# A change to a kernel

A Trainium2 kernel in raw Bass. Each change is traced through the code before it is run; then its result is given, and at the end why.

## The kernel

This version passes the check below. Parts that the changes do not touch are left out, as marked.

~~~python
from contextlib import ExitStack
import concourse.bass as bass
import numpy as np
from concourse import mybir
ALU = mybir.AluOpType
ACT = mybir.ActivationFunctionType
F32 = mybir.dt.float32
F32R = mybir.dt.float32r
AX_X = mybir.AxisListType.X
P = 128
B, NQ, DIM = 2, 64, 256
TOK = B * NQ
NCTX, CTX = 1024, 512
KT = DIM // P
CT = CTX // P
# ... lines 16 to 18 left out
PAIRS = H0 // 2
HA = 4
F, E = 1024, 8
FT = F // P
H1, DH1 = 16, 16
DIN, DST, NH, HD = 512, 128, 8, 64
CONV, TAPS = DIN + 2 * DST, 4
CHT = CONV // P
PAD = NQ + TAPS - 1
POOL, SD, RETDIM = 50, 64, 16
QUARTERS = [(hf, k) for hf in range(2) for k in range(KT)]
XM = [(part, hf, k) for hf in range(2) for part in range(2) for k in range(KT)]
# ... lines 31 to 36 stand in the diff
         + ["f2b"] + [f"f2e{e}" for e in range(E)] + ["xat", "mb1", "mb2", "mb3"]
         + [f"m1e{e}" for e in range(E)] + [f"m2e{e}" for e in range(E)])
SPLIT = [u for u in UNITS if u[:3] in ("f1e", "f2b", "f2e", "m1e", "m2e")]
RELEASE = {u: n + 1 for n, u in enumerate([u for u in UNITS if u not in SPLIT])}
HALF, SLOTS = UNIT // 2, 4
MOE0 = 2 * SPLIT.index("m1e0")
def half_of(u, n):
    return 2 * SPLIT.index(u) + n
def _made_by(maker_of, p):
    maker = maker_of(p)
# ... lines 47 to 59 stand in the diff
    return half_used(p - SLOTS)
def hi_done(p):
# ... lines 62 to 68 stand in the diff
        e = -1 if u == "f2b" else int(u[3:])
        return "y_ps", e + 2 if u[0] == "f" else E + 2 + e + 1
    return "w_used", 1 + sum(1 for q in range(p) if not (SPLIT[q // 2][1] == "2" and q % 2))
NR, NA, NB, NC = 4, 5, 3, 4
ROWS_OF = [(jp, kh) for jp in range(2) for kh in range(2)]
SELF_BANK = ((4, 7), (5, 6))
CONST = {}
COLS = {}
VECS = {}
def _lay(table, items):
    at = 0
    for name, n in items:
        table[name] = (at, at + n)
        at += n
    return at
NCONST = _lay(CONST, [("ident", P), ("neghalf", 1), ("ones", P), ("same", P), ("causal", P), ("tie", P), ("neg", P),
# ... lines 85 to 88 left out
NVECS = _lay(VECS, [("ln_scale", DIM), ("ln_bias", DIM), ("ln_g", DIM), ("ln_b", DIM), ("bo", DIM),
                    ("qk_gamma", 2 * DH0), ("gate_b2", E), ("nv", DH0), ("b_proj", DIM), ("norm_w", DIM),
# ... lines 91 to 93 left out
N_RSQRT, RSQRT_K, RSQRT_Q, RSQRT_PAIR = 10, 3, 4, 7
# ... lines 95 to 100 left out
STAGE = (0, 1, 2, 3, 0, 1, 4, 0, 1, 4, 0, 5, 1, 4, 0, 5)
QK_SET = (2, 1, 3, 2, 3, 2, 3, 3)
QK_AFTER = {j: 1 + max(i for i in range(j) if QK_SET[i] == QK_SET[j]) for j in range(3, PAIRS)}
LATE_KEYS = {r: r - 4 for r in range(4, 4 + PAIRS)}
def plan_places():
    last, plan = {}, []
    def put(unit, place, after=None):
# ... lines 108 to 114 stand in the diff
        last[place] = unit
        plan.append((unit, place, need))
    for unit, place in zip(UNITS[:7], (0, 1, 2, 3, 2, 0, 1)):
        put(unit, place)
        if unit in ("wout", "att"):
            plan[-1][2].append(("ql_sb", PAIRS + (PAIRS // 2 if unit == "wout" else PAIRS)))
    cycle = list(range(NR, NR + NA + NB))
    units = UNITS[UNITS.index("f1b"):]
    freed = units.index("xat") + 1 + len(cycle)
    for n, unit in enumerate(units[:freed]):
        place = cycle[n % len(cycle)]
        put(unit, place, after="wout" if n < len(cycle) else None)
    for n in range(NC):
        put(units[freed + n], NR + NA + NB + n, after="xat")
    for n, unit in enumerate(units[freed + NC:]):
# ... lines 130 to 132 left out
PLACE = {unit: place for unit, place, _ in PLAN}
LANDED = {unit: 16 * sum(1 for _, q, _ in PLAN[:n + 1] if q == place) for n, (unit, place, _) in enumerate(PLAN)}
def bc(ap, axis, n):
    shape = list(ap.shape)
    shape.insert(axis, n)
    return ap.unsqueeze(axis).to_broadcast(shape)
def cut(base, at, *free):
    n = 1
    for f in free:
        n *= f
    ap = base[:, at:at + n]
    if len(free) == 1:
        return ap
    axes = "abcd"[:len(free)]
    return ap.rearrange(f"p ({' '.join(axes)}) -> p {' '.join(axes)}", **dict(zip(axes, free)))
ONCE = {
# ... lines 149 to 153 left out
    "scalar_made": [
        "sqk_ready", "qr_sb", "sqq_ready", "qTA_sb", "kTA_sb", "simA_exp", "ptA_sb", "gT_sb", "xat_dup", "k1_sb", "rb_sb", "expA", "xbc_sbA", "dte",
# ... lines 156 to 162 left out
def perceiver_kernel(nc, x_in, ctx_in, ctxT_in, units_in, const_in, cols_in, vecs_in, rows_in, gate_in, out):
    with ExitStack() as stack:
# ... lines 165 to 167 left out
        def ev(name):
            if name not in names:
                names[name] = stack.enter_context(nc.semaphore(name))
            return names[name]
# ... lines 172 to 175 left out
        def tick(name):
            kind = next(k for k, results in ONCE.items() if name in results)
            ticked[kind].append(name)
            assert ticked[kind] == ONCE[kind][:len(ticked[kind])], "ONCE is not in the program's order"
            return ev(kind), 1
# ... lines 181 to 191 left out
        with ExitStack() as pairs:
            acts = pairs.enter_context(nc.sbuf_tensor("acts", [P, 3 * UNIT], F32R))
        scr = sb("scr", 3 * UNIT)
        with ExitStack() as pairs:
            WH, WL23, WL01 = [pairs.enter_context(nc.sbuf_tensor(name, [P, n, HALF], F32R))
                              for name, n in (("w_hi", SLOTS), ("w_lo23", 2), ("w_lo01", 2))]
        fixed = sb("fixed", NR * UNIT)
        pbuf = sb("pbuf", 4 * 1152)
        work = sb("work", PAIRS * TOK)
# ... lines 201 to 207 left out
        xT = sb("xT", KT, TOK)
        vsb = sb("vsb", DIM)
        small = sb("small", 320)
        def c_(name):
            return const[:, CONST[name][0]:CONST[name][1]]
        def p_(name):
            return cols[:, COLS[name][0]:COLS[name][1]]
        def v_(name):
            return vecs[:, VECS[name][0]:VECS[name][1]]
# ... lines 217 to 224 left out
        ident = c_("ident")
        cw = p_("conv_w").rearrange("p (t k) -> p t k", t=CHT)
        W = [stack.enter_context(nc.psum_tensor(f"W{n}", [P, 1024], F32)) for n in range(4)]
        def bank(n):
            return W[n // 2][:, 512 * (n % 2):512 * (n % 2) + 512]
        st6, mv = cut(small, 0, 6), cut(small, 6, 2)
        ve, rstd = cut(small, 8, 1), cut(small, 9, 1)
        ve2, rstd2 = cut(small, 300, 2), cut(small, 302, 2)
        mx = cut(small, 10, 2)
        zs = cut(small, 12, 2)
        stat = cut(small, 16, ROWT, 2)
        null_s = cut(small, 48, B * PAIRS)
        negm = cut(small, 64, B * PAIRS)
        rinv0, w_null = cut(small, 80, ROWT), cut(small, 96, ROWT)
# ... lines 239 to 245 stand in the diff
        z1s, rinv1 = cut(small, 224, B * PAIRS), cut(small, 240, B * PAIRS)
        dta, dtm, dtn, dte = (cut(small, 256 + 8 * n, NH) for n in range(4))
        dt, expA, dtA, dtAn = (cut(small, 128 + 8 * n, NH) for n in range(4))
        dneg, cums = cut(small, 160, NH), cut(small, 168, NH)
        scz, sct, score, msum, mtrue, cnt, rm = (cut(small, 288 + n, 1) for n in range(7))
        lmax, zsum, zrec = (cut(small, 297 + n, 1) for n in range(3))
        rl, req, mask = (cut(small, 176 + 8 * n, E) for n in range(3))
        rmax, rsel, rneg, rz, gate = (cut(small, 304 + n, 1) for n in range(5))
        hmask = cut(small, 310, 2)
        top = scr[:, UNIT:]
        op = [cut(top, 1024 * n, CT, 4, NQ) for n in range(2)]
        oT0 = cut(top, 2048, PAIRS, TOK)
        probs0 = cut(pbuf, 0, 2, NCTX)
        stage = [cut(top, 3072, CHUNK), cut(pbuf, 2048, CHUNK)] \
            + [cut(fixed, PLACE["wv0"] * UNIT + n * CHUNK, CHUNK) for n in range(2)] \
            + [cut(pbuf, 3072, CHUNK), cut(work, 0, CHUNK)]
        QF = cut(work, 0, PAIRS, TOK)
        NVL = cut(vsb, 0, 2, DH0)
        DW = [cut(hn, P * n, 2, NQ) for n in range(2)]
        gatew = cut(pbuf, 4096, KT, DIM)
        KN, QR, QKT = cut(scr, 0, DIM), cut(scr, 256, DIM), cut(scr, 512, 4, TOK)
        PA, VSW = cut(scr, 1024, HA, NQ), cut(scr, 1280, DIM)
        SA, PTA, SQ = cut(scr, 1536, HA, NQ), cut(scr, 1792, HA // 2, TOK), cut(scr, 2304, 2, DIM)
        XS = [cut(acts, UNIT * n, E, KT, TOK) for n in range(2)]
# ... lines 270 to 275 stand in the diff
        def w_slot(part, p):
            n = p % SLOTS
            return WH[:, n, :] if part == 0 else (WL01[:, n, :] if n < 2 else WL23[:, n - 2, :])
        def half_in(p):
            return unit(SPLIT[p // 2])[:, (p % 2) * HALF:(p % 2 + 1) * HALF]
        QZ = cut(scr, 0, 4, B, 2, NQ)
        WDUP = cut(scr, 2048, KT, 2, 4, P)
        PT1 = [cut(scr, 2048 + 1152 * n, 9, TOK) for n in range(2)]
        SELF, K1 = cut(scr, 4352, B, PAIRS, NQ), cut(scr, 5376, 4, TOK)
        PV = cut(ctxmem, (NB + NC) * UNIT, ROWT, P)
        RSEL, RB, OT1 = cut(work, 0, ROWT, 32), cut(work, 512, KT, TOK), cut(work, 768, KT, TOK)
        probs1 = cut(pbuf, 0, 4, 1152)
        XP, C1 = cut(scr, 0, CHT, B, PAD), cut(scr, 832, CHT, TOK)
        XC, TH = cut(scr, 1600, CHT, TOK), cut(scr, 2368, CHT * TOK)
        ZS, ZT, ZW = cut(scr, 3136, DIN), cut(scr, 3648, DIN), cut(scr, 4160, DIN)
        DTX, Y2, GM = cut(scr, 4672, DIN), cut(scr, 5184, DIN), cut(scr, 5696, TOK)
        DX = cut(scr, 0, DIN)
        EX, MT = cut(pbuf, 0, NH, TOK), cut(pbuf, 1024, NH, TOK)
        YA, YGT, YSQ = cut(pbuf, 2048, DIN), cut(pbuf, 2560, 4, TOK), cut(scr, 3648, DIN)
        PQ, KM, VM = cut(pbuf, 3072, 2, TOK), cut(pbuf, 3328, TOK), cut(pbuf, 3456, DIM)
        SCB, SCT, CMP, CMP2, KEEP, KEEPS = (cut(pbuf, 3712 + P * n, P) for n in range(6))
        LG, PEN, PM, PMT = (cut(work, P * n, P) for n in range(4))
        RET, RETT = cut(work, 512, DIM), cut(work, 768, KT, TOK)
# ... lines 299 to 306 left out
        def q_raw(j):
            at = PLACE["wq" if j < PAIRS // 2 else "wk0"] * UNIT + (j % (PAIRS // 2)) * CT * P
            return cut(fixed, at, CT, 2, NQ)
# ... lines 310 to 314 left out
        def chunk_in(n):
            return (ev(f"first_chunk{n}"), 16) if n < 4 else (ev(f"chunk{STAGE[n]}"), 16 * STAGE[4:n + 1].count(STAGE[n]))
# ... lines 317 to 323 left out
        def f32(ap):
            return ap.bitcast(F32)
        block = stack.enter_context(nc.Block())
        @block.sync
        def _(sync):
            sync.dma_start(x[:, :], x_in).then_inc(ev("x_in"), 16)
            first = CONST["ones"][0]
            sync.dma_start(const[:, 0:first], const_in[:, 0:first]).then_inc(ev("const_in"), 16)
            def load(n):
                name, place, waits = PLAN[n]
                for sem, count in waits:
                    sync.wait_ge(ev(sem), count)
# ... lines 336 to 338 left out
            def load_keys(half, done):
                part = slice(half * HALF, (half + 1) * HALF)
# ... lines 341 to 350 left out
            for n in range(3, len(PLAN)):
                load(n)
                if PLAN[n][0] == "f2e0":
                    for b in range(B):
                        for jp, kh in ROWS_OF:
                            at = 64 * jp + 32 * kh
                            src = ctxT_in[b, 0:DIM, kh * 512:(kh + 1) * 512].rearrange("(m j p) k -> j p m k", j=2, p=32)
                            sync.dma_start(KEYS[at:at + 32, b], src[jp]).then_inc(ev("ctxT_in"), 16)
# ... lines 359 to 367 left out
        def _(pool):
            def load_chunk(n):
                before = [m for m in range(n) if STAGE[m] == STAGE[n]]
                if before:
                    pool.wait_ge(ev("ctx_lo"), before[-1] + 1)
                if STAGE[n] == 5 and not before:
                    pool.wait_ge(ev("qp_ps"), PAIRS)
                pool.dma_start(stage_of(n), chunk_src(n)).then_inc(chunk_in(n)[0], 16)
            def keep_w(part, p):
                if part == 0:
                    u = SPLIT[p // 2]
                    pool.wait_ge(ev(f"place{PLACE[u]}"), LANDED[u])
# ... lines 380 to 389 stand in the diff
                src, dst, wide = {RSQRT_K: (ssq[:, 0:HA], rqk[:, 0:HA], HA), RSQRT_Q: (ssq[:, HA:], rqk[:, HA:], HA),
                                  RSQRT_PAIR: (ve2, rstd2, 2)}.get(n, (ve, rstd, 1))
                pool.tensor_tensor(dst, src, c_("neghalf").to_broadcast([P, wide]), ALU.pow)\
                    .then_inc(ev("rstd_ready"), 1)
                if n == 0:
                    pool.dma_start(cols[:, :], cols_in).then_inc(ev("cols_in"), 16)
                    for k in range(4, CHUNKS):
                        load_chunk(k)
                        if k == 7:
# ... lines 399 to 407 stand in the diff
                            .then_inc(ev("pads_zero"), 1)
                    for p in range(MOE0, MOE0 + SLOTS):
                        keep_w(0, p)
# ... lines 411 to 419 stand in the diff
            def keep_xT(ps):
                turned[0] += 1
                act.wait_ge(ev("xT_ps"), turned[0])
                act.copy(xT[:, :, :], ps[:, 0:DIM].rearrange("p (k t) -> p k t", k=KT)).then_inc(ev("xT_sb"), 1)
            def keep_w_hi(u, halves=(0, 1)):
                for p in [half_of(u, n) for n in halves]:
                    act.wait_ge(ev(f"place{PLACE[u]}"), LANDED[u])
                    act.wait_ge(ev(slot_free(p)[0]), slot_free(p)[1])
                    act.copy(w_slot(0, p), half_in(p)).then_inc(ev(hi_done(p)[0]), 1)
            def hidden(n, func):
                for hf in range(2):
                    if hf == 0:
                        act.wait_ge(ev("pre_ps"), n + 1)
                    else:
                        last = half_used(half_of(("f1e", "m1e")[n] + str(E - 1), 1))
                        act.wait_ge(ev(last[0]), last[1])
                    act.activation(U[:, hf * 512:(hf + 1) * 512], bank(4 + hf), func).then_inc(ev("u_ready"), 1)
                for hf in range(2):
                    act.wait_ge(ev("uT_ps"), 2 * n + hf + 1)
                    act.copy(UTS[0][:, 4 * hf:4 * hf + 4, :], bank(6 + hf).rearrange("p (t m) -> p t m", t=4))\
                        .then_inc(ev("uh_sb"), 1)
            def keep_hi(n):
# ... lines 442 to 446 left out
                act.copy(chunk_of(n, 0), stage_of(n)).then_inc(ev("ctx_hi"), 1)
# ... lines 448 to 450 left out
            act.mul(QF[:, 0:4], bank(6).rearrange("p (j t) -> p j t", j=4), DH0 ** -0.5).then_inc(ev("qf_sbA"), 1)
            def keep_q(j):
                act.wait_ge(ev("qp_ps"), j + 1)
                act.copy(q_raw(j), q_keys(j, 1)).then_inc(ev("q_raw"), 1)
                act.copy(q_split(0, j), q_keys(j, 0)).then_inc(ev("qh_sb"), 1)
            def keep_first_q():
                act.wait_ge(ev("qp_ps"), 1)
                act.copy(q_split(0, 0), q_keys(0, 0)).then_inc(ev("qh_sb"), 1)
# ... lines 459 to 461 left out
                act.copy(q_raw(0), q_keys(0, 1)).then_inc(ev("q_raw"), 1)
            def keep_q_hi(j):
                act.wait_ge(ev("sim_done"), j + 1)
                act.wait_ge(ev("q_raw"), j + 1)
                act.copy(q_split(0, j), q_raw(j)).then_inc(ev("qh_sb"), 1)
            def keep_probs_hi(r):
                for c in range(2):
                    act.wait_ge(ev("pt_ps"), 2 * r + c + 1)
                    act.copy(PT[0][:, 4 * c:4 * c + 4, (r % 2) * P:(r % 2 + 1) * P],
                             bank(4 + c).rearrange("p (t m) -> p t m", t=4)).then_inc(ev("ph_sb"), 1)
            def keep_op(g):
                for c in range(CT):
# ... lines 474 to 478 left out
                    act.copy(op[g % 2][:, c], bank67("op_sb", CT * g + c)[:, 0:2 * P].rearrange("p (h q) -> p h q", h=4))\
                        .then_inc(ev("op_sb"), 1)
            def softmax0(r):
# ... lines 482 to 489 left out
                act.mul(probs0[:, r % 2, :], probs0[:, r % 2, :], rinv0[:, r:r + 1]).then_inc(ev("probs_ready"), 1)
# ... lines 491 to 515 left out
            act.copy(QR, bank(3)[:, 0:DIM]).then_inc(*tick("qr_sb"))
            act.activation(SQ[:, 1], bank(3)[:, 0:DIM], ACT.Square).then_inc(*tick("sqq_ready"))
            act.wait_ge(*made("vA_ps"))
            act.copy(vsb[:, :], bank(6)[:, 0:DIM])
            act.copy(VSW, bank(7)[:, 0:DIM]).then_inc(ev("v_sb"), 1)
            act.wait_ge(*made("qTA_ps"))
            act.copy(QKT[:, 0:2], bank(4)[:, 0:DIM].rearrange("p (t m) -> p t m", t=2)).then_inc(*tick("qTA_sb"))
            act.wait_ge(*made("kTA_ps"))
            act.copy(QKT[:, 2:4], bank(5)[:, 0:DIM].rearrange("p (t m) -> p t m", t=2)).then_inc(*tick("kTA_sb"))
            act.wait_ge(*made("simA_max"))
            act.activation(SA, SA, ACT.Exp, scale=DH0 ** -0.5).then_inc(*tick("simA_exp"))
            keep_w_hi("f1e0", [0])
            act.wait_ge(*made("ptA_ps"))
            act.copy(PTA, bank(5)[:, 0:DIM].rearrange("p (t m) -> p t m", t=2)).then_inc(*tick("ptA_sb"))
            keep_xT(bank(0))
            keep_w_hi("f1e0", [1])
            keep_xT(bank(0))
            keep_w_hi("f1e1", [0])
            act.wait_ge(*made("gh_ps"))
            act.wait_ge(ev("cols_in"), 16)
            for o in range(KT):
# ... lines 537 to 552 stand in the diff
                keep_w_hi(f"f2e{e}")
            act.wait_ge(ev(f"place{PLACE['xat']}"), LANDED["xat"])
            for k in range(KT):
                w = unit("xat")[:, k * 768:k * 768 + 512].rearrange("p (j d) -> p j d", d=32)
                ins = act.copy(WDUP[:, k].rearrange("p n m (j u d) -> p (n m j) u d", j=2, u=2), bc(w, 2, 2))
            ins.then_inc(*tick("xat_dup"))
            act.activation(z1[:, 0, 0:1], c_("neghalf"), ACT.Exp)
            keep_xT(bank(4))
            act.wait_ge(*made("k1_ps"))
            act.copy(K1, bank(7).rearrange("p (m t) -> p m t", m=4)).then_inc(*tick("k1_sb"))
            def keep_own(b, jp):
# ... lines 564 to 567 left out
                act.copy(SELF[:, b].rearrange("p (m j) q -> p m j q", j=2)[:, :, jp, :],
# ... lines 569 to 573 left out
            for r in range(ROWT + 2):
                if r >= 2:
                    q = r - 2
                    for n, (t, bk) in enumerate(((0, 4), (6, 7))):
# ... lines 578 to 580 left out
                        act.copy(PT1[q % 2][:, t:t + 3, :], bank(bk)[:, 0:3 * P].rearrange("p (t m) -> p t m", t=3))\
                            .then_inc(ev("pt1_sbA"), 1)
                if r < ROWT:
# ... lines 584 to 594 left out
                    if r == 0:
                        act.wait_ge(*made("v1_ps"))
                        act.copy(vsb[:, :], bank(4)[:, 0:DIM]).then_inc(ev("v_sb"), 1)
                        keep_own(1, 0)
            act.wait_ge(*made("rb_ps"))
            act.copy(RB, bank(1)[:, 0:DIM].rearrange("p (i t) -> p i t", i=KT)).then_inc(*tick("rb_sb"))
            act.activation(expA, v_("A_log"), ACT.Exp).then_inc(*tick("expA"))
            keep_xT(bank(0))
            act.wait_ge(*made("xbc_ps"))
            act.copy(XP[:, 4:6, :, TAPS - 1:], bank(3)[:, 0:2 * TOK].rearrange("p (t b q) -> p t b q", t=2, b=B))\
# ... lines 605 to 619 left out
            act.copy(cums, bank(5)[:, 0:NH]).then_inc(*tick("cums"))
            act.wait_ge(*made("cums"))
            for h in range(NH):
                ex = act.activation(EX[:, h, :], W[1][:, h * TOK:(h + 1) * TOK], ACT.Exp, bias=cums[:, h:h + 1])
            ex.then_inc(*tick("ex_ready"))
            act.wait_ge(*made("G_ps"))
            act.mul(GM, bank(6)[:, 0:TOK], 0.25).then_inc(*tick("gm_ready"))
# ... lines 627 to 630 left out
            act.copy(PQ[0:SD], bank(2)[0:SD, 0:2 * TOK].rearrange("p (n t) -> p n t", n=2)).then_inc(*tick("pq_sb"))
# ... lines 632 to 634 left out
            act.copy(KM[0:SD, :], bank(3)[0:SD, 0:TOK]).then_inc(*tick("km_sb"))
            act.wait_ge(*made("vm_ps"))
            act.copy(VM, bank(4)[:, 0:DIM]).then_inc(*tick("vm_sb"))
# ... lines 638 to 640 left out
            act.copy(PMT, bank(0)[:, 0:P]).then_inc(*tick("pmT_sb"))
            act.wait_ge(*made("retT_ps"))
            act.copy(RETT, bank(3)[:, 0:DIM].rearrange("p (k t) -> p k t", k=KT)).then_inc(*tick("retT_sb"))
# ... lines 644 to 647 left out
            act.copy(HNS[0], hn[:, :]).then_inc(*tick("hn_hi"))
# ... lines 649 to 651 left out
            act.copy(MASKT[0:E, :], bank(0)[0:E, 0:TOK]).then_inc(*tick("maskT_sb"))
            for n, (hf, k) in enumerate(QUARTERS):
                act.wait_ge(ev("xm_ps"), XM_AT[0][n] + 1)
                act.copy(XS[0][:, 4 * hf:4 * hf + 4, k, :], bank(XM_BANK[XM_AT[0][n]]).rearrange("p (e t) -> p e t", e=4))\
                    .then_inc(ev("xh_sb"), 1)
            for e in range(2, E):
                keep_w_hi(f"m1e{e}")
            keep_w_hi("m2e0")
            hidden(1, ACT.Gelu)
            for e in range(1, E):
                keep_w_hi(f"m2e{e}")
        @block.vector
        def _(dve):
            steps, asked, given = [0], [0], [0]
            def step(ins):
                steps[0] += 1
                ins.then_inc(ev("vector_step"), 1)
                dve.wait_ge(ev("vector_step"), steps[0])
            def rsqrt(ins, meanwhile=None):
                asked[0] += 1
                ins.then_inc(ev("var_ready"), 1)
# ... lines 673 to 675 left out
            def twice_normed(v, eps):
                return dve.tensor_scalar(v, mv[:, 1:2], 1.0 + eps, eps * eps, ALU.mult, ALU.add)
            def moments(src):
                step(dve.bn_stats(st6, src))
                step(dve.bn_aggr(mv, st6))
            def norm(src, dst, eps):
                moments(src)
                rsqrt(dve.tensor_scalar(ve, mv[:, 1:2], eps, None, ALU.add))
                return dve.tensor_scalar(dst, src, mv[:, 0:1], rstd, ALU.subtract, ALU.mult)
            def give(ins):
                given[0] += 1
# ... lines 687 to 697 stand in the diff
                    dve.tensor_tensor(UTS[1][:, 4 * hf:4 * hf + 4, :], bank(6 + hf).rearrange("p (t m) -> p t m", t=4),
                                      f32(UTS[0][:, 4 * hf:4 * hf + 4, :]), ALU.subtract).then_inc(ev("ul_sb"), 1)
            dve.memset(hn[:, 0:P], 1.0).then_inc(ev("warm_in"), 1)
            dve.wait_ge(ev("x_in"), 16)
            give(norm(x[:, :], xn[:, :], 1e-5))
            def keep_lo(n):
                dve.wait_ge(ev("ctx_hi"), n + 1)
                dve.tensor_tensor(chunk_of(n, 1), stage_of(n), f32(chunk_of(n, 0)), ALU.subtract)\
# ... lines 706 to 710 left out
            def keep_q_lo(b, j):
                dve.wait_ge(ev("qh_sb"), b * PAIRS + j + 1)
                dve.tensor_tensor(q_split(1, j), q_raw(j) if b else q_keys(j, 0), f32(q_split(0, j)), ALU.subtract)\
                    .then_inc(ev("ql_sb"), 1)
            def keep_probs_lo(r):
                for c in range(2):
                    dve.wait_ge(ev("ph_sb"), 2 * r + c + 1)
                    at = (slice(None), slice(4 * c, 4 * c + 4), slice((r % 2) * P, (r % 2 + 1) * P))
                    dve.tensor_tensor(PT[1][at], bank(4 + c).rearrange("p (t m) -> p t m", t=4), f32(PT[0][at]),
                                      ALU.subtract).then_inc(ev("pl_sb"), 1)
# ... lines 721 to 725 left out
            def softmax0(r):
# ... lines 727 to 741 left out
                step(dve.tensor_tensor(z, stat[:, r, 0:1], stat[:, r, 1:2], ALU.add))
                dve.reciprocal(rinv0[:, r:r + 1], z).then_inc(ev("rinv_ready"), 1)
            def null_probs(g):
# ... lines 745 to 749 left out
                dve.tensor_tensor(DW[g % 2], bc(c_("fold"), 1, 2), bc(w_null[:, 2 * g:2 * g + 2], 2, NQ), ALU.mult)\
# ... lines 751 to 755 left out
            for r in range(ROWT + 1):
# ... lines 757 to 763 left out
                if r == 2:
                    dve.wait_ge(ev("vecs_in"), 16)
                    dve.tensor_tensor(NVL, bc(v_("nv"), 1, 2), bc(c_("headof"), 2, DH0), ALU.mult).then_inc(*tick("nv_ready"))
                    gammas = v_("qk_gamma")
                    step(dve.tensor_tensor(gammas[:, 0:DH0], gammas[:, 0:DH0], gammas[:, DH0:], ALU.mult))
                    step(dve.tensor_tensor(x[:, :], x[:, :], v_("ln_bias"), ALU.add))
# ... lines 770 to 785 left out
            rsqrt(dve.tensor_scalar(ve, mv[:, 1:2], 1e-6, None, ALU.add),
                  lambda: dve.scalar_tensor_tensor(out=xn[:, :], in0=bank(0)[:, 0:DIM], scalar=mv[:, 0:1], in1=v_("ln_scale"),
                                                   op0=ALU.subtract, op1=ALU.mult))
            step(dve.scalar_tensor_tensor(out=x[:, :], in0=xn[:, :], scalar=rstd, in1=x[:, :], op0=ALU.mult, op1=ALU.add))
            moments(x[:, :])
            rsqrt(twice_normed(ve, 1e-5),
                  lambda: dve.scalar_tensor_tensor(out=xn[:, :], in0=x[:, :], scalar=mv[:, 0:1], in1=v_("ln_g"),
                                                   op0=ALU.subtract, op1=ALU.mult))
            give(dve.scalar_tensor_tensor(out=xn[:, :], in0=xn[:, :], scalar=rstd, in1=v_("ln_b"), op0=ALU.mult, op1=ALU.add))
            step(dve.tensor_tensor(x[:, :], x[:, :], v_("bo"), ALU.add))
            dve.wait_ge(*made("sqk_ready"))
            step(dve.tensor_reduce(ssq[:, 0:HA], SQ[:, 0].rearrange("p (h d) -> p h d", h=HA), AX_X, ALU.add))
            kn4 = KN.rearrange("p (h d) -> p h d", h=HA)
            rsqrt(dve.tensor_scalar(ssq[:, 0:HA], ssq[:, 0:HA], 1.0 / DH0, 1e-16, ALU.mult, ALU.max),
                  lambda: dve.tensor_tensor(kn4, bank(2)[:, 0:DIM].rearrange("p (h d) -> p h d", h=HA),
                                            bc(v_("qk_gamma")[:, 0:DH0], 1, HA), ALU.mult))
            dve.tensor_tensor(kn4, kn4, bc(rqk[:, 0:HA], 2, DH0), ALU.mult).then_inc(*tick("kn_ready"))
            dve.wait_ge(*made("sqq_ready"))
            step(dve.tensor_reduce(ssq[:, HA:], SQ[:, 1].rearrange("p (h d) -> p h d", h=HA), AX_X, ALU.add))
            rsqrt(dve.tensor_scalar(ssq[:, HA:], ssq[:, HA:], 1.0 / DH0, 1e-16, ALU.mult, ALU.max))
            dve.wait_ge(*made("simA_ps"))
            for m in range(2):
                ins = dve.tensor_reduce(smax[:, 2 * m:2 * m + 2], bank(m)[:, 0:2 * NQ].rearrange("p (i q) -> p i q", i=2),
                                        AX_X, ALU.max)
            step(ins)
            for h in range(HA):
                i, m = h // 2, h % 2
                ins = dve.tensor_scalar(SA[:, h], bank(m)[:, i * NQ:(i + 1) * NQ], smax[:, 2 * m + i:2 * m + i + 1],
                                        rqk[:, HA + h:HA + h + 1], ALU.subtract, ALU.mult)
            ins.then_inc(*tick("simA_max"))
            dve.wait_ge(*made("simA_exp"))
            step(dve.tensor_reduce(ssum, SA, AX_X, ALU.add))
            step(dve.reciprocal(srec, ssum))
            dve.tensor_tensor(PA, SA, bc(srec, 2, NQ), ALU.mult).then_inc(*tick("probsA"))
            keep_w_lo("f1e0", [0])
            dve.wait_ge(*made("outA_ps"))
            step(dve.tensor_tensor(x[:, :], bank(2)[:, 0:DIM], x[:, :], ALU.add))
            give(norm(x[:, :], hn[:, :], 1e-5))
            keep_w_lo("f1e0", [1])
            keep_w_lo("f1e1", [0])
            dve.wait_ge(ev("hg_ready"), 2)
            step(dve.tensor_reduce(hmean, HG.rearrange("p k (b s) -> p k b s", b=B), AX_X, ALU.add))
            dve.wait_ge(ev("cols_in"), 16)
            dve.tensor_tensor(HM.rearrange("p k (b e) -> p k b e", b=B),
                              bc(p_("gw2").rearrange("p (k e) -> p k e", k=KT), 2, B), bc(hmean, 3, E), ALU.mult)\
# ... lines 831 to 851 stand in the diff
            for n in range(E + 1):
                if n < E:
                    keep_w_lo(f"f2e{n}")
                dve.wait_ge(ev("y_ps"), n + 1)
                if n == 0:
                    dve.tensor_tensor(x[:, :], bank(0)[:, 0:DIM], x[:, :], ALU.add).then_inc(ev("y_used"), 1)
                else:
                    dve.scalar_tensor_tensor(out=x[:, :], in0=bank(n % 4)[:, 0:DIM], scalar=gtok[:, n - 1:n],
                                             in1=x[:, :], op0=ALU.mult, op1=ALU.add).then_inc(ev("y_used"), 1)
                dve.wait_ge(ev("y_used"), n + 1)
            give(norm(x[:, :], hn[:, :], 1e-5))
            step(dve.tensor_tensor(x[:, :], x[:, :], v_("b_proj"), ALU.add))
            step(dve.tensor_reduce(hmask, c_("hmask").rearrange("p (g h) -> p h g", h=2), AX_X, ALU.add))
            dve.wait_ge(*made("q1_ps"))
            for b in range(B):
                q = bank(5).rearrange("p (m t) -> p m t", m=4)[:, :, b * NQ:(b + 1) * NQ]
                dve.tensor_tensor(QZ[:, :, b], bc(q, 2, 2), bc(bc(hmask, 1, 4), 3, NQ), ALU.mult)\
                    .then_inc(ev("qz_ready"), 1)
            for r in range(ROWT + 4):
# ... lines 871 to 895 left out
                if r == ROWT:
                    dve.wait_ge(ev("exp1_done"), ROWT)
                    step(dve.tensor_tensor(z1s, z1[:, :, 0], z1[:, :, 1], ALU.add))
                    step(dve.reciprocal(rinv1, z1s))
                    dve.tensor_tensor(RSEL, bc(rinv1, 2, 32), bc(c_("ownhead"), 1, ROWT), ALU.mult)\
# ... lines 901 to 906 left out
            step(dve.tensor_tensor(x[:, :], bank(2)[:, 0:DIM], x[:, :], ALU.add))
            moments(x[:, :])
            step(dve.tensor_scalar(ve2[:, 0:1], mv[:, 1:2], 1e-5, None, ALU.add))
            rsqrt(twice_normed(ve2[:, 1:2], 1e-5),
                  lambda: dve.scalar_tensor_tensor(out=xn[:, :], in0=x[:, :], scalar=mv[:, 0:1], in1=v_("norm_w"),
                                                   op0=ALU.subtract, op1=ALU.mult))
            give(dve.tensor_scalar(xn[:, :], xn[:, :], rstd2[:, 1:2], None, ALU.mult))
            step(dve.tensor_scalar(hn[:, :], x[:, :], mv[:, 0:1], rstd2[:, 0:1], ALU.subtract, ALU.mult))
            step(dve.tensor_tensor(x[:, :], x[:, :], hn[:, :], ALU.add))
# ... lines 916 to 920 left out
            step(dve.tensor_tensor(dta, bank(5)[:, 0:NH], v_("dt_bias"), ALU.add))
# ... lines 922 to 925 left out
            for k in range(TAPS - 1):
                for t in range(CHT):
# ... lines 928 to 930 left out
                    ins = dve.scalar_tensor_tensor(out=c1, in0=XP[:, t, :, k:k + NQ], scalar=cw[:, t, k:k + 1], in1=c1,
                                                   op0=ALU.mult, op1=ALU.add)
                    if k < TAPS - 2 and t == CHT - 1:
                        step(ins)
                if k == TAPS - 3:
                    dve.wait_ge(*made("dtl"))
                    step(dve.tensor_tensor(dt, dtm, dte, ALU.add))
                    step(dve.tensor_tensor(dtAn, dt, expA, ALU.mult))
                    dve.tensor_scalar(dtA, dtAn, -1.0, None, ALU.mult).then_inc(*tick("dtA_ready"))
            ins.then_inc(*tick("conv_done"))
            dve.wait_ge(*made("conv_tanh"))
            dve.scalar_tensor_tensor(out=XC.rearrange("p t m -> p (t m)"), in0=TH, scalar=1.0,
                                     in1=C1.rearrange("p t m -> p (t m)"), op0=ALU.add, op1=ALU.mult)\
                .then_inc(*tick("xs_act"))
            step(dve.scalar_tensor_tensor(out=ZS, in0=ZT, scalar=1.0, in1=bank(4), op0=ALU.add, op1=ALU.mult))
            dve.wait_ge(*made("xs_ps"))
            step(dve.scalar_tensor_tensor(out=DTX.rearrange("p (h d) -> p h d", h=NH),
                                          in0=bank(1).rearrange("p (h d) -> p h d", h=NH), scalar=0.5,
                                          in1=bc(dt, 2, HD), op0=ALU.mult, op1=ALU.mult))
            dve.wait_ge(*made("ex_ready"))
            dve.wait_ge(*made("gm_ready"))
            dve.tensor_tensor(MT, EX, bc(GM, 1, NH), ALU.mult).then_inc(*tick("M_ready"))
            t4 = "p (t m) -> p t m"
            step(dve.scalar_tensor_tensor(out=DX.rearrange(t4, t=4), in0=XC[:, 0:4, :], scalar=0.5, in1=bc(p_("D"), 2, TOK),
                                          op0=ALU.mult, op1=ALU.mult))
            step(dve.scalar_tensor_tensor(out=ZW.rearrange(t4, t=4), in0=ZS.rearrange(t4, t=4), scalar=0.5,
                                          in1=bc(p_("gnorm_w"), 2, TOK), op0=ALU.mult, op1=ALU.mult))
# ... lines 958 to 973 left out
            dve.tensor_scalar(SCB, c_("ones"), score, None, ALU.mult).then_inc(*tick("scb_ready"))
# ... lines 975 to 979 left out
            dve.tensor_tensor(CMP, CMP, CMP2, ALU.add).then_inc(*tick("cmp_ready"))
# ... lines 981 to 1007 left out
            dve.tensor_tensor(HNS[1], hn[:, :], f32(HNS[0]), ALU.subtract).then_inc(*tick("hn_lo"))
# ... lines 1009 to 1015 left out
            for hf in range(2):
                dve.tensor_tensor(DM.rearrange("p (e t) -> p e t", e=E)[:, 4 * hf:4 * hf + 4], bc(ident, 1, 4),
                                  bc(mask[:, 4 * hf:4 * hf + 4], 2, TOK), ALU.mult).then_inc(ev("dm_ready"), 1)
# ... lines 1019 to 1030 left out
            for n in range(E + 1):
# ... lines 1032 to 1035 left out
                if n == 0:
                    ins = dve.scalar_tensor_tensor(out=x[:, :], in0=bank(0)[:, 0:DIM], scalar=gate, in1=x[:, :],
                                                   op0=ALU.mult, op1=ALU.add)
                else:
                    ins = dve.scalar_tensor_tensor(out=x[:, :], in0=bank(n % 4)[:, 0:DIM], scalar=mask[:, n - 1:n],
                                                   in1=x[:, :], op0=ALU.mult, op1=ALU.add)
                ins.then_inc(ev("y_used"), 1)
                dve.wait_ge(ev("y_used"), m + 1)
        @block.tensor
        def _(pe):
            turned, taken = [0], [0]
            def need(u):
# ... lines 1048 to 1126 left out
            def free67(kind, n):
                at = uses67.index((kind, n))
                if at >= 2:
                    before, m = uses67[at - 2]
                    pe.wait_ge(ev(before), m + 1)
# ... lines 1132 to 1171 left out
            for r in range(ROWT + 1):
                if r < ROWT:
                    sim(r)
                if r == 0:
# ... lines 1176 to 1180 left out
                    for n in range(ROWT):
                        b, j = n // PAIRS, n % PAIRS
                        for hh in range(2):
                            rows = slice(hh * DH0, (hh + 1) * DH0)
# ... lines 1185 to 1197 left out
            need("wout")
# ... lines 1199 to 1214 left out
            need("att")
            wa = unit("att")[:, 0:KT * 768].rearrange("p (k n) -> p k n", k=KT)
            wo = unit("att")[:, KT * 768:].rearrange("p (k n) -> p k n", k=KT)
            for done, bk, lo in (("kA_ps", 2, DIM), ("qA_ps", 3, 0)):
                for k in range(KT):
                    mm = pe.matmul(bank(bk)[:, 0:DIM], xT[:, k, :], wa[:, k, lo:lo + DIM], start=(k == 0), stop=(k == KT - 1))
                mm.then_inc(*tick(done))
            for k in range(KT):
                pe.matmul(bank(6)[:, 0:DIM], xT[:, k, :], wa[:, k, 2 * DIM:], start=(k == 0), stop=(k == KT - 1))
            for k in range(KT):
                for b in range(B):
                    mm = pe.matmul(bank(7)[(1 - b) * NQ:(2 - b) * NQ, 0:DIM], xT[:, k, b * NQ:(b + 1) * NQ], wa[:, k, 2 * DIM:],
# ... lines 1227 to 1238 left out
            for h in range(HA):
                i, m = h // 2, h % 2
                rows = slice(m * DH0, (m + 1) * DH0)
                for b in range(B):
                    own = slice(b * NQ, (b + 1) * NQ)
# ... lines 1244 to 1254 left out
            for h in range(HA):
                i, m = h // 2, h % 2
                rows = slice(m * DH0, (m + 1) * DH0)
# ... lines 1258 to 1262 left out
            for k in range(KT):
                mm = pe.matmul(bank(2)[:, 0:DIM], xT[:, k, :], wo[:, k, :], start=(k == 0), stop=(k == KT - 1))
            mm.then_inc(*tick("outA_ps"))
            stay_warm(3, 9)
            turn_x(bank(0), hn, let_go=True)
            pe.wait_ge(ev("gatew_in"), 16)
            for o in range(KT):
                for k in range(KT):
                    mm = pe.matmul(bank(1)[:, o * P:(o + 1) * P], gatew[:, k, o * P:(o + 1) * P], xT[:, k, :],
                                   start=(k == 0), stop=(k == KT - 1))
# ... lines 1273 to 1280 stand in the diff
                return mm
            def layer1(u, e, biases=None):
                if e == E - 1:
                    for hf in range(2):
                        pe.matmul(bank(4 + hf), biases, bias_rows[0:biases.shape[0], 512 * hf:512 * (hf + 1)],
                                  start=False, stop=False)
                def products(p):
                    k = p % 2
                    for hf in range(2):
                        for n, (a, z) in enumerate(TERMS):
                            last = k == 1 and n == 2 and e == E - 1
                            mm = pe.matmul(bank(4 + hf), XS[a][:, e, k, :], w_slot(z, p)[:, hf * 512:(hf + 1) * 512],
# ... lines 1293 to 1298 left out
            need("f1b")
            def base(hf):
                for k in range(KT):
                    mm = pe.matmul(bank(4 + hf), xT[:, k, :], w[:, k, hf * 512:(hf + 1) * 512], start=(k == 0), stop=False)
                return mm
            base(0)
            pe.wait_ge(*made("hm_ready"))
            for k in range(KT):
                mm = pe.matmul(bank(2)[:, 0:B * E], c_("ones"), HM[:, k, :], start=(k == 0), stop=(k == KT - 1))
# ... lines 1308 to 1314 stand in the diff
                layer1(f"f1e{e}", e, GT[0:E + 1, :])
                if e == 0:
                    pe.wait_ge(ev("gtok_ready"), 3)
                    pe.transpose(bank(3)[0:E + 1, 0:P], gtok, ident).then_inc(ev("gT_ps"), 1)
            def turn_hidden(n):
                for hf in range(2):
                    pe.wait_ge(ev("u_ready"), 2 * n + hf + 1)
# ... lines 1322 to 1325 left out
            def layer2(u, n):
                if n % (E + 1) >= 4:
                    pe.wait_ge(ev("y_used"), n - 3)
                def products(p):
                    if u in ("f2b", "m2e0"):
                        pe.wait_ge(ev("ul_sb"), 2 * (n // (E + 1)) + p % 2 + 1)
                    for t in range(4 * (p % 2), 4 * (p % 2) + 4):
                        for i, (a, z) in enumerate(TERMS):
                            mm = pe.matmul(bank(n % (E + 1) % 4)[:, 0:DIM], UTS[a][:, t, :],
                                           w_slot(z, p)[:, (t % 4) * DIM:(t % 4 + 1) * DIM], start=(t == 0 and i == 0),
# ... lines 1336 to 1340 left out
            pe.matmul(bank(0)[:, 0:DIM], GT[0:E + 1, :], bias_rows[0:E + 1, F:], start=False, stop=True)\
# ... lines 1342 to 1346 left out
            need("xat")
# ... lines 1348 to 1350 left out
            for n, bk in enumerate((5, 7)):
                for m in range(4):
                    for k in range(KT):
                        mm = pe.matmul(bank(bk)[:, m * P:(m + 1) * P], WDUP[:, k, n, m, :], xT[:, k, :],
                                       start=(k == 0), stop=(k == KT - 1))
                mm.then_inc(*tick(("q1_ps", "k1_ps")[n]))
            def sim1(r):
# ... lines 1358 to 1362 left out
                for kh in range(2):
                    at = 64 * (j % 2) + 32 * kh
                    mm = pe.matmul(W[r % 2][:, kh * 512:(kh + 1) * 512],
                                   QZ[at:at + 32, j // 2, b].rearrange("p h q -> p (h q)"),
                                   KEYS[at:at + 32, b, j // 2, :], start=True, stop=True)
# ... lines 1368 to 1370 left out
            def own_scores(b):
                pe.wait_ge(ev("qz_ready"), B)
                for j in range(PAIRS):
                    m, at = j // 2, 64 * (j % 2)
                    mm = pe.matmul(bank(SELF_BANK[b][j % 2])[:, m * NQ:(m + 1) * NQ],
                                   QZ[at:at + 32, m, b].rearrange("p h q -> p (h q)"),
                                   K1[at:at + 32, m, b * NQ:(b + 1) * NQ], start=True, stop=True)
# ... lines 1378 to 1385 left out
            for k in range(KT):
                mm = pe.matmul(bank(4)[:, 0:DIM], xT[:, k, :], wx[:, k, 512:768], start=(k == 0), stop=(k == KT - 1))
# ... lines 1388 to 1401 left out
            def attend1(r):
# ... lines 1403 to 1407 left out
                for t in range(9):
                    v = ctxN[:, b, t, 32 * j:32 * j + 32] if t < 8 else vsb[:, 32 * j:32 * j + 32]
                    at = 32 * (t % 4)
                    mm = pe.matmul(bank(6)[at:at + 32, (r % 4) * P:(r % 4 + 1) * P], v, PT1[r % 2][:, t, :],
# ... lines 1412 to 1474 left out
            pe.matmul(bank(5)[:, 0:NH], c_("causal"), dtAn, start=True, stop=True).then_inc(*tick("decay_ps"))
# ... lines 1476 to 1525 left out
            pe.matmul(bank(1)[:, 0:P], c_("ones"), CMP, start=True, stop=True).then_inc(*tick("rank_ps"))
# ... lines 1527 to 1647 left out
~~~

## The check

Each version is built for the chip and then run in the instruction-level simulator with its race detector on. The run must end, and the outputs must be finite and agree with the reference within bounds. A version can fail by a data race, a semaphore race, a deadlock, NaN or inf, wrong values, a read of memory that it has not written, or a refusal by the build. The simulator fills memory that was never written with NaN and refuses most reads of bytes that still belong to an earlier tile.

## Change 1, to the kernel above

~~~diff
--- before.py
+++ after.py
@@ -31,6 +31,8 @@
 XM_BANK = (1, 7, 2, 3, 6, 0, 1, 7)
 XM_AT = [[XM.index((part, hf, k)) for hf, k in QUARTERS] for part in range(2)]
 GIVEN_MOE = 7
+GATED = ((0, 1), (1, 2), (2, 4), (4, 6), (6, 8))
+GROUP_OF = [n for n, (lo, hi) in enumerate(GATED) for _ in range(lo, hi)]
 UNIT = 2048
 TERMS = ((0, 0), (0, 1), (1, 0))
 UNITS = (["wq", "wk0", "wk1", "wv0", "wv1", "wout", "att", "f1b"] + [f"f1e{e}" for e in range(E)]
@@ -47,13 +49,8 @@
     return maker, 1 + sum(1 for q in range(p) if maker_of(q) == maker)
 def hi_maker(p):
     return "gpsimd" if MOE0 <= p < MOE0 + SLOTS else "scalar"
-LO_SPLIT = 704
-def lo_parts(p):
-    if hi_maker(p) == "gpsimd":
-        return {"gpsimd": (0, HALF)}
-    if p < SLOTS:
-        return {"vector": (0, HALF)}
-    return {"vector": (0, LO_SPLIT), "gpsimd": (LO_SPLIT, HALF)}
+def lo_maker(p):
+    return "gpsimd" if hi_maker(p) == "gpsimd" else "vector"
 def slot_free(p):
     if p < SLOTS:
         return "units_used", RELEASE["wout" if p < 2 else "att"]
@@ -62,7 +59,8 @@
     maker, n = _made_by(hi_maker, p)
     return "hi_by_" + maker, n
 def lo_done(p):
-    return [("lo_by_" + maker, sum(1 for q in range(p + 1) if maker in lo_parts(q))) for maker in lo_parts(p)]
+    maker, n = _made_by(lo_maker, p)
+    return "lo_by_" + maker, n
 def half_used(p):
     u = SPLIT[p // 2]
     if u[1] == "2" and p % 2:
@@ -108,7 +106,7 @@
         need = []
         before = last.get(place)
         if before in SPLIT:
-            need += lo_done(half_of(before, 1))
+            need.append(lo_done(half_of(before, 1)))
         count = max(RELEASE.get(before, 0), RELEASE.get(after, 0))
         if count:
             need.append(("units_used", count))
@@ -239,7 +237,6 @@
         ssq, rqk = cut(small, 112, 8), cut(small, 120, 8)
         smax, ssum, srec = cut(small, 128, 4), cut(small, 132, 4), cut(small, 136, 4)
         hmean = cut(small, 140, KT, B)
-        gmix = cut(small, 144, B, E)
         gtok = cut(small, 160, E + 1)
         selfmax = cut(small, 176, B * PAIRS)
         z1 = cut(small, 192, B * PAIRS, 2)
@@ -270,6 +267,8 @@
         UTS = [cut(acts, 2 * UNIT + F * n, FT, TOK) for n in range(2)]
         HNS = [cut(acts, 2 * UNIT + F + DIM * n, DIM) for n in range(2)]
         DM = cut(acts, 2 * UNIT, E * TOK)
+        gates = cut(pbuf, 1152, E, KT, B)
+        XG = [cut(pbuf, at, 2 * KT * B, NQ) for at in (1280, 3328)]
         U = cut(work, 0, F)
         HG, HM, GT = cut(pbuf, 0, KT, TOK), cut(pbuf, 256, KT, B * E), cut(pbuf, 304, TOK)
         MASKT = cut(pbuf, 0, TOK)
@@ -380,10 +379,9 @@
                     pool.wait_ge(ev(slot_free(p)[0]), slot_free(p)[1])
                     pool.tensor_copy(w_slot(0, p), half_in(p)).then_inc(ev(hi_done(p)[0]), 1)
                 else:
-                    lo, hi = lo_parts(p)["gpsimd"]
                     pool.wait_ge(ev(hi_done(p)[0]), hi_done(p)[1])
-                    pool.tensor_tensor(w_slot(1, p)[:, lo:hi], half_in(p)[:, lo:hi], f32(w_slot(0, p)[:, lo:hi]),
-                                       ALU.subtract).then_inc(ev("lo_by_gpsimd"), 1)
+                    pool.tensor_tensor(w_slot(1, p), half_in(p), f32(w_slot(0, p)), ALU.subtract)\
+                        .then_inc(ev(lo_done(p)[0]), 1)
             pool.wait_ge(ev("const_in"), 16)
             for n in range(N_RSQRT):
                 pool.wait_ge(ev("var_ready"), n + 1)
@@ -399,9 +397,6 @@
                             pool.dma_start(vecs[:, :], vecs_in.partition_broadcast(P)).then_inc(ev("vecs_in"), 16)
                             pool.dma_start(bias_rows[0:E + 1, :], rows_in[0:E + 1, :]).then_inc(ev("rows_in"), 16)
                             pool.dma_start(gatew, gate_in).then_inc(ev("gatew_in"), 16)
-                if n == 5:
-                    for p in range(SLOTS, MOE0):
-                        keep_w(1, p)
                 if n == 6:
                     for m in range(4):
                         pool.memset(probs1[:, m, NCTX + NQ * (1 - m % 2):NCTX + NQ * (2 - m % 2)], 0.0)\
@@ -411,9 +406,6 @@
                         keep_w(1, p)
                 if n == 7:
                     pool.memset(XP[:, :, :, 0:TAPS - 1], 0.0).then_inc(ev("xp_zero"), 1)
-                if n == N_RSQRT - 1:
-                    for p in range(MOE0 + SLOTS, 2 * len(SPLIT)):
-                        keep_w(1, p)
         @block.scalar
         def _(act):
             turned = [0]
@@ -537,16 +529,21 @@
                 act.activation(HG[:, o, :], bank(1)[:, o * P:(o + 1) * P], ACT.Relu, bias=p_("gate_b1")[:, o:o + 1])\
                     .then_inc(ev("hg_ready"), 1)
             keep_w_hi("f1e1", [1])
-            act.wait_ge(ev("gmix_ready"), 1)
-            for e in range(E):
-                for b in range(B):
-                    act.mul(XS[0][:, e, :, b * NQ:(b + 1) * NQ], xT[:, :, b * NQ:(b + 1) * NQ], gmix[:, b, e:e + 1])\
-                        .then_inc(ev("xh_ready"), 1)
-                if e >= 2:
+            def keep_gated_hi(n):
+                lo, hi = GATED[n]
+                act.wait_ge(ev("xg_ready"), n + 1)
+                act.copy(XS[0][:, lo:hi].rearrange("p e k t -> p (e k t)"),
+                         XG[n % 2][:, 0:4 * (hi - lo)].rearrange("p g q -> p (g q)")).then_inc(ev("xh_ready"), 1)
+            for n in range(3):
+                keep_gated_hi(n)
+            keep_w_hi("f1e2")
+            act.wait_ge(ev("gT_ps"), 1)
+            act.copy(GT[0:E + 1, :], bank(3)[0:E + 1, 0:TOK]).then_inc(*tick("gT_sb"))
+            keep_w_hi("f1e3")
+            for n in (3, 4):
+                keep_gated_hi(n)
+                for e in range(*GATED[n]):
                     keep_w_hi(f"f1e{e}")
-                if e == 2:
-                    act.wait_ge(ev("gT_ps"), 1)
-                    act.copy(GT[0:E + 1, :], bank(3)[0:E + 1, 0:TOK]).then_inc(*tick("gT_sb"))
             keep_w_hi("f2b")
             hidden(0, ACT.Gelu_apprx_tanh)
             for e in range(E):
@@ -687,11 +684,9 @@
                 ins.then_inc(ev("xn_ready"), 1)
             def keep_w_lo(u, halves=(0, 1)):
                 for p in [half_of(u, n) for n in halves]:
-                    if "vector" in lo_parts(p):
-                        lo, hi = lo_parts(p)["vector"]
-                        dve.wait_ge(ev(hi_done(p)[0]), hi_done(p)[1])
-                        dve.tensor_tensor(w_slot(1, p)[:, lo:hi], half_in(p)[:, lo:hi], f32(w_slot(0, p)[:, lo:hi]),
-                                          ALU.subtract).then_inc(ev("lo_by_vector"), 1)
+                    dve.wait_ge(ev(hi_done(p)[0]), hi_done(p)[1])
+                    dve.tensor_tensor(w_slot(1, p), half_in(p), f32(w_slot(0, p)), ALU.subtract)\
+                        .then_inc(ev(lo_done(p)[0]), 1)
             def use_hidden(n):
                 for hf in range(2):
                     dve.wait_ge(ev("uh_sb"), 2 * n + hf + 1)
@@ -831,21 +826,44 @@
                 .then_inc(*tick("hm_ready"))
             keep_w_lo("f1e1", [1])
             dve.wait_ge(*made("g_ps"))
-            dve.scalar_tensor_tensor(out=gmix, in0=bank(2)[:, 0:B * E].rearrange("p (b e) -> p b e", b=B),
-                                     scalar=1.0 / NQ, in1=bc(v_("gate_b2"), 1, B), op0=ALU.mult, op1=ALU.add)\
+            g_sum = bank(2)[:, 0:B * E].rearrange("p (b e) -> p e b", b=B)
+            dve.scalar_tensor_tensor(out=gates, in0=bc(g_sum, 2, KT), scalar=1.0 / NQ,
+                                     in1=bc(bc(v_("gate_b2"), 2, KT), 3, B), op0=ALU.mult, op1=ALU.add)\
                 .then_inc(ev("gmix_ready"), 1)
             dve.wait_ge(ev("gmix_ready"), 1)
-            for e in range(E):
-                for b in range(B):
-                    dve.wait_ge(ev("xh_ready"), B * e + b + 1)
-                    dve.scalar_tensor_tensor(out=XS[1][:, e, :, b * NQ:(b + 1) * NQ], in0=xT[:, :, b * NQ:(b + 1) * NQ],
-                                             scalar=gmix[:, b, e:e + 1], in1=f32(XS[0][:, e, :, b * NQ:(b + 1) * NQ]),
-                                             op0=ALU.mult, op1=ALU.subtract).then_inc(ev("xl_ready"), 1)
-                if e == 0:
-                    dve.tensor_copy(gtok[0:NQ, 0:E], gmix[0:NQ, 0, :]).then_inc(ev("gtok_ready"), 1)
-                    dve.tensor_copy(gtok[NQ:P, 0:E], gmix[NQ:P, 1, :]).then_inc(ev("gtok_ready"), 1)
-                    dve.tensor_copy(gtok[:, E:E + 1], c_("ones")[:, 0:1]).then_inc(ev("gtok_ready"), 1)
-                if e >= 2:
+            xT4 = xT.rearrange("p k (b q) -> p (k b) q", b=B)
+            def scale_gated(n):
+                lo, hi = GATED[n]
+                dst = XG[n % 2].rearrange("p (e g) q -> p e g q", e=2)
+                g = gates.rearrange("p e k b -> p e (k b)")
+                if hi - lo == 1:
+                    ins = dve.tensor_tensor(dst[:, 0], xT4, bc(g[:, lo], 2, NQ), ALU.mult)
+                else:
+                    ins = dve.tensor_tensor(dst, bc(xT4, 1, 2), bc(g[:, lo:hi], 3, NQ), ALU.mult)
+                ins.then_inc(ev("xg_ready"), 1)
+            def keep_gated_lo(n):
+                lo, hi = GATED[n]
+                dve.wait_ge(ev("xh_ready"), n + 1)
+                at = slice(lo, hi)
+                dve.tensor_tensor(XS[1][:, at].rearrange("p e k t -> p (e k t)"),
+                                  XG[n % 2][:, 0:4 * (hi - lo)].rearrange("p g q -> p (g q)"),
+                                  f32(XS[0][:, at]).rearrange("p e k t -> p (e k t)"), ALU.subtract)\
+                    .then_inc(ev("xl_ready"), 1)
+            for n in range(2):
+                scale_gated(n)
+            for n in range(2):
+                keep_gated_lo(n)
+            scale_gated(2)
+            dve.tensor_copy(gtok[0:NQ, 0:E], gates[0:NQ, :, 0, 0]).then_inc(ev("gtok_ready"), 1)
+            dve.tensor_copy(gtok[NQ:P, 0:E], gates[NQ:P, :, 0, 1]).then_inc(ev("gtok_ready"), 1)
+            dve.tensor_copy(gtok[:, E:E + 1], c_("ones")[:, 0:1]).then_inc(ev("gtok_ready"), 1)
+            keep_gated_lo(2)
+            for e in (2, 3):
+                keep_w_lo(f"f1e{e}")
+            for n in (3, 4):
+                scale_gated(n)
+                keep_gated_lo(n)
+                for e in range(*GATED[n]):
                     keep_w_lo(f"f1e{e}")
             keep_w_lo("f2b")
             use_hidden(0)
@@ -1273,8 +1291,8 @@
             mm.then_inc(*tick("gh_ps"))
             def split_products(u, products):
                 for p in (half_of(u, 0), half_of(u, 1)):
-                    for made_by, count in lo_done(p):
-                        pe.wait_ge(ev(made_by), count)
+                    made_by, count = lo_done(p)
+                    pe.wait_ge(ev(made_by), count)
                     mm = products(p)
                     if half_used(p)[0] == "w_used":
                         mm.then_inc(ev("w_used"), 1)
@@ -1308,7 +1326,7 @@
             mm.then_inc(*tick("g_ps"))
             base(1).then_inc(ev("units_used"), 1)
             for e in range(E):
-                pe.wait_ge(ev("xl_ready"), B * (e + 1))
+                pe.wait_ge(ev("xl_ready"), GROUP_OF[e] + 1)
                 if e == E - 1:
                     pe.wait_ge(*made("gT_sb"))
                     pe.wait_ge(ev("rows_in"), 16)
~~~

### Trace

1. The diff, in order.
   - `GATED` and `GROUP_OF` are added: five groups of experts and the group of each.
   - `LO_SPLIT`/`lo_parts` become `lo_maker`, and `lo_done` returns one pair. Semaphores: `lo_by_vector`, `lo_by_gpsimd`.
   - `plan_places` appends that one pair.
   - `gmix` leaves `small`; `gates` and two `XG` buffers enter `pbuf`.
   - Pool writes whole low halves, and its blocks at `n == 5` and `n == N_RSQRT - 1` go.
   - Scalar makes `XS[0]` by group copies. Semaphores: `xg_ready`, `xh_ready`.
   - Vector computes `gates`, scales into `XG`, makes `XS[1]` and all non-Pool low halves.
   - Tensor waits for one `lo_done` pair, and for `xl_ready` at `GROUP_OF[e] + 1`.

2. Low-half counts. `SPLIT` holds 8 f1e, 1 f2b, 8 f2e, 8 m1e and 8 m2e units, so `MOE0 = 34`, and halves 34 to 37 belong to gpsimd.
   - p=0 gives `lo_by_vector` 1, p=33 gives 34, p=37 gives `lo_by_gpsimd` 4, p=38 gives `lo_by_vector` 35.
   - Vector issues the printed halves in that order: f1e0 to f1e7, f2b, f2e0 to f2e7.
   - The second half of a unit follows the first on the same maker, so the single pair in `need.append(lo_done(half_of(before, 1)))` covers both reads of the place.

3. The guard `if "vector" in lo_parts(p)` goes with the block. Would Vector now also make halves 34 to 37? Scalar's loop is `for e in range(2, E): keep_w_hi(f"m1e{e}")`. Vector's m1e calls stand in lines 1019 to 1030, left out, so no fault can be drawn from them. The Pool call `keep_w(1, p)` after `n == 6` remains for the four gpsimd halves.

4. Do the removed Pool blocks take a needed wait with them? Each `keep_w(1, p)` waited only for `hi_done(p)`, and `keep_w_lo` still waits for it. High writing waits for `slot_free(p)`, which covers the last matmul read of the matching low slot. Nothing else rode on those blocks.

5. Memory. `gates` is 8·2·2 = 32 words: `pbuf` 1152 to 1184. Each `XG` is 8·64 = 512 words: 1280 to 1792 and 3328 to 3840.
   - `HG` is 0 to 256, `HM` 256 to 288, `GT` 304 to 432, `gatew` 4096 to 4608. No overlap among live buffers.
   - Earlier contents are `probs0` and context stages. Vector's own split and attention work, and its `outA_ps` wait, come later than those uses.

6. Does Pool's zeroing of `probs1` hit `XG[1]`? For m=2 the columns are 2304 + 1088 = 3392 to 3456, inside it. Pool does this at n=6, after `var_ready` 7. Counting Vector's calls: 0 the first norm, 1 and 2 the layer norms, 3 K, 4 Q, 5 the norm before the experts, 6 the norm after `y_ps`. By then Vector has waited for `xh_ready` 5 and its own reads of `XG` precede on a path through `xl_ready`, the matmuls and `y_ps`. The overlap is ordered.

7. `XG` by hand. Vector writes groups 0 and 1 (`xg_ready` 1, 2). Scalar waits 1, copies to `XS[0]` expert 0, giving `xh_ready` 1, then expert 1.
   - `keep_gated_lo(0)` waits `xh_ready` 1. Scalar's copy followed `xg_ready` 1, so Vector's read of its own write is fenced, which the Trainium skill's VectorE page requires of same-engine read-after-write.
   - Group 2 overwrites `XG[0]` after that wait and after Vector's read. `xl_ready` from `keep_gated_lo(0)` is not waited for by Vector; `keep_gated_lo(1)` stands between. The skill's VectorE page says a next op that is not held may start earlier. Both ops stream ascending through one in-order queue, and the earlier subtract entered a whole instruction before.
   - Group 3 reuses `XG[1]` after `xh_ready` 2, group 4 reuses `XG[0]` after `xh_ready` 3. Last group: `xl_ready` 5.

8. Shapes. In `scale_gated`, `dst` is [P,2,4,64], `bc(xT4, 1, 2)` matches, and `bc(g[:, lo:hi], 3, NQ)` is [P,2,4,64]. The order (k b) q equals the k, t order of `XS`. The single case is [P,4,64]. The flat copies are 256 or 512 words on both sides.
   - `gates` input: `g_sum` is [P,8,2] with steps 1 and 8, widened to [P,8,2,2]; the bias is widened likewise. One PSUM input, the other in SBUF, which the skill's PSUM page permits.

9. Is this `scalar_tensor_tensor` legal with three free dims? Input 0 steps 1, 0, 8 and cannot merge. The passing `tensor_tensor` into `QZ` has three free dims, but the printed `scalar_tensor_tensor` calls have two at most. The Trainium skill does not say the limit for this instruction. `xT.rearrange` is also called on the value of `sb(...)`, whose definition is left out. Both remain a build risk, not a finding.

10. `gates` is fenced by `gmix_ready` before `scale_gated` and the `gtok` copies. `gates[0:NQ, :, 0, 0]` is batch 0 and `[..., 0, 1]` batch 1, the same values as before. `gtok_ready` reaches 3.

11. Could the new orders deadlock?
    - Scalar: groups 0 to 2, then f1e2, which needs f1e0 used. Tensor's e=0 needs `xl_ready` 1 and early low halves, so it runs.
    - Then `gT_ps`: it needs `gtok_ready` 3, set by Vector after `scale_gated(2)` without waiting for f1e2. f1e3 needs f1e1 used, with `xl_ready` 2.
    - Vector makes low f1e2 and f1e3, then group 3; Scalar answers with group 3 and f1e4, f1e5, which need e=2 and e=3, `xl_ready` 3. The last turn is group 4, f1e6, f1e7, `xl_ready` 5.
    - f2b and f2e0 need f1e6 and f1e7 used; Vector's loop at n makes f2e{n} before waiting `y_ps` n+1, and f2e1 needs only f2b used. The chain moves on.

12. Scalar's dropped `gmix_ready` wait is covered by `xg_ready`, issued after it on Vector. `tick("gT_sb")` still falls between `ptA_sb` and `xat_dup`.

13. Nothing printed fails on every schedule. The riskiest new access is the reuse of the two `XG` buffers, closed by `dve.wait_ge(ev("xh_ready"), n + 1)`. What remains open is the build's view of the three-dim `scalar_tensor_tensor`. A pass is expected.

Verdict before the run: it passes the check (chance of passing: 70 in 100).

### Result

The version was refused by the build.

~~~text
AssertionError: scalar_tensor_tensor: in0 lowers to [[1024, 128], [1, 8], [0, 2], [8, 2]], which has 3 free dimensions of more than one element; the compiler back end takes at most two besides the partition dimension (contiguous dimensions merge: slice or rearrange the operand so that they do, or issue one scalar_tensor_tensor per outer index) (the compiler back end: "ScalarTensorTensor instruction requires 2D or 3D inputs")
  line 1663, in kernel: perceiver_kernel(nc, *args, result)
  line 660, in perceiver_kernel: @block.vector
  line 830, in _: dve.scalar_tensor_tensor(out=gates, in0=bc(g_sum, 2, KT), scalar=1.0 / NQ,
~~~

## Trying a fix

Step 9 raised this fault as a risk: `in0=bc(g_sum, 2, KT)` lowers to `[1, 8], [0, 2], [8, 2]`, its E, KT and B dimensions, which cannot merge, against a limit of two. One instruction per `k` drops the middle dimension from both inputs and output; no other printed `scalar_tensor_tensor` has three.

~~~diff
--- before.py
+++ after.py
@@ -828,7 +828,8 @@
             dve.wait_ge(*made("g_ps"))
             g_sum = bank(2)[:, 0:B * E].rearrange("p (b e) -> p e b", b=B)
-            dve.scalar_tensor_tensor(out=gates, in0=bc(g_sum, 2, KT), scalar=1.0 / NQ,
-                                     in1=bc(bc(v_("gate_b2"), 2, KT), 3, B), op0=ALU.mult, op1=ALU.add)\
-                .then_inc(ev("gmix_ready"), 1)
+            for k in range(KT):
+                ins = dve.scalar_tensor_tensor(out=gates[:, :, k, :], in0=g_sum, scalar=1.0 / NQ,
+                                               in1=bc(v_("gate_b2"), 2, B), op0=ALU.mult, op1=ALU.add)
+            ins.then_inc(ev("gmix_ready"), 1)
             dve.wait_ge(ev("gmix_ready"), 1)
             xT4 = xT.rearrange("p k (b q) -> p (k b) q", b=B)
~~~

Each instruction now has free dimensions 8 and 2: the sum steps 1 and 8, the bias 1 and 0, the output 4 and 1. Together they fill the same 32 words. The increment sits on the last of two in-order Vector instructions, as at `simA_max`, so the count stays 1. The refusal may have hidden a later fault: `xT.rearrange`, the left-out m1e calls on Vector or a left-out use of `pbuf`. None is shown, so a pass is likelier. Chance of passing: 76 in 100.

The patched version failed with a data race.

~~~text
RaceCondition: Single-core race (core 0)
WRITE(pbuf) without proper synchronization with prior op READ(pbuf) which is DVE instruction #205, but this WRITE is only synchronized with DVE instructions through #204.
Prior Instruction I-1455 : DVE TensorTensor wait:S[xh_ready]>=1 out=[dt.float32r@acts_set+2048:[[6144, 128], [1, 256]]] in=[dt.float32@pbuf_set+1280:[[4608, 128], [1, 256]], dt.float32@acts_set:[[6144, 128], [1, 256]]] op=AluOpType.subtract  update:S[xl_ready]++1
Current Instruction I-1458 : DVE TensorTensor out=[dt.float32@pbuf_set+1280:[[4608, 128], [1, 512]]] in=[dt.float32@xT_set:[[256, 128], [0, 2], [1, 256]], dt.float32@pbuf_set+1160:[[4608, 128], [1, 8], [0, 64]]] op=AluOpType.mult  update:S[xg_ready]++1
~~~

### A second try, on top of the first

The run shows the first fault gone: the version builds, and another fault that the refusal hid now shows. The prior instruction is `keep_gated_lo(0)`, DVE #205, which reads 256 words at `pbuf` 1280. The current one is `scale_gated(2)`, which writes 512 words there. Vector's last completed knowledge of itself is `xh_ready` 2, which follows `xg_ready` 2 from #204, `scale_gated(1)`. Step 7 saw that `xl_ready` 1 is not waited for and wrongly trusted queue order. A repair can put that wait before the write, and of the change's `scale_gated` calls only `scale_gated(2)` needs it. Group 3 is preceded by the wait for `xh_ready` 3, through `xg_ready` 3, issued after `keep_gated_lo(1)`; group 4 by `xh_ready` 4, through `xg_ready` 4, issued after `keep_gated_lo(2)`.

~~~diff
--- before.py
+++ after.py
@@ -855,4 +855,5 @@
             for n in range(2):
                 keep_gated_lo(n)
+            dve.wait_ge(ev("xl_ready"), 1)
             scale_gated(2)
             dve.tensor_copy(gtok[0:NQ, 0:E], gates[0:NQ, :, 0, 0]).then_inc(ev("gtok_ready"), 1)
~~~

The count 1 is reached by `keep_gated_lo(0)`, which is issued before the wait, so no deadlock arises. The increment of `keep_gated_lo(1)`, which the wait does not count, is ordered after the counted one on the same engine, so the semaphore is safe. Groups 3 and 4 are fenced already. The simulator stopped at its first race, so a later one may remain in `pbuf`, or in left-out Vector calls for m1e halves; the printed lines show none. Chance of passing: 82 in 100.

The patched version passed the check.

The run confirms that one more wait removes the reported race; the first try alone had already removed the refusal. The second edit was not run without the first, and the patched version was not run on a chip. Together they cure both faults. Given up is a possible overlap: `scale_gated(2)` now waits until `keep_gated_lo(0)` has completed. A guard inside `scale_gated` for `n >= 2` could hold the wait as well. The m1e calls stay unseen, as the forecasts allowed.

## Why change 1 failed

The rule comes from the build's message: contiguous dimensions merge, and a `scalar_tensor_tensor` operand may then keep at most two free dimensions of more than one element. The replaced call kept to it: its sum merged into one run of `B * E` words and its bias had two dimensions.

The race has its own rule: a write over bytes that Vector itself read earlier needs a wait ordered after that read, or an explicit drain between the two; the race detector does not count Vector's queue order. Before the change there was no `XG` buffer to reuse; Vector took `xT` straight into `XS[1]`, each part written once in that loop.

On a chip. The build refuses this version, so no program exists and nothing reaches a chip.

The trace in hindsight. Step 9 reached the right line. It found that "Input 0 steps 1, 0, 8 and cannot merge" and that the printed `scalar_tensor_tensor` calls have at most two free dimensions. It then left the matter as "a build risk, not a finding", and step 13 forecast a pass. Step 13's "Nothing printed fails on every schedule" was false: the refused line is printed, and the build refuses it before any schedule. The limit of two stands in the message. The printed evidence pointed at it: the replaced call used at most two free dimensions, and the three-dimension `QZ` write uses `tensor_tensor`, another instruction. The other risk of step 9, `xT.rearrange`, was none: the patched version keeps that call.

Steps 7 and 13 also closed a second place on too little. `dve.wait_ge(ev("xh_ready"), n + 1)` orders Scalar's read of `XG[n % 2]` before its reuse, but not Vector's own subtract, which comes after that wait. Step 7 saw that Vector did not wait for that subtract's `xl_ready`, and let the in-order queue stand in for it. Once the refusal was gone, the race detector reported exactly this reuse at group 2. The wait for `xh_ready` 2 that stands before group 2's write is ordered only after `scale_gated(1)`, which was issued before the subtract. For groups 3 and 4 the wait for `xh_ready` 3 or 4 is ordered after the subtract in question, and no further wait was needed there for the patched version to pass.

To carry over. When a change reshapes or widens a `scalar_tensor_tensor` operand, write out each operand's step and count pairs, merge the contiguous ones, and count at most two free dimensions of more than one element. A limit that another instruction, such as `tensor_tensor`, meets does not settle it. When a change reuses a buffer, look, for each earlier read, for a wait before the new write that is ordered after that read, also where both are on Vector. A wait that merely stands between the two in the code is not enough.
